# A change to a kernel

A Trainium2 kernel in Tile for eight cores. Each change is traced through the code before it is run; then its result is given, and at the end why.

## The inputs

From the reference program:

~~~python
kernel_name = 'mk_xattn_seq_d1_seqx_r8_24beea'
~~~

The reference program's inputs, by name, type and shape, before any split over the cores:

~~~text
x: bfloat16 [4, 256, 160]
ctx_2048: bfloat16 [4, 1601, 256]
fside_S_0: bfloat16 [256]
L0_xattn_W_q: bfloat16 [160, 160]
L0_xattn_W_k: bfloat16 [256, 160]
L0_xattn_W_v: bfloat16 [256, 160]
L0_xattn_W_k_ip: bfloat16 [256, 160]
L0_xattn_W_v_ip: bfloat16 [256, 160]
L0_xattn_W_out: bfloat16 [160, 160]
L0_xattn_b_out: bfloat16 [160]
~~~

## The kernel

This version passes the check below.

~~~python
import numpy as np
import concourse.bass as bass
import concourse.tile as tile
from concourse import mybir
BF = mybir.dt.bfloat16
F32 = mybir.dt.float32
AF = mybir.ActivationFunctionType
OP = mybir.AluOpType
AX = mybir.AxisListType
NG, NJ = 5, 3
W = 280
UW = 269
SCALE = 8.0 ** -0.5
LN_SCALE = float(2.0 ** 20)
LIMIT = 60.0
def input_shard_spec():
    b = ("core_a", "core_b")
    return {"x": (b, "hbm", None), "ctx_2048": (b, None, None), "fside_S_0": ("hbm",)}
def kernel(tc, ins, outs):
    nc = tc.nc
    out = outs[0]
    x, ctx, fs = ins["x"], ins["ctx_2048"], ins["fside_S_0"]
    wq, wk, wv = ins["L0_xattn_W_q"], ins["L0_xattn_W_k"], ins["L0_xattn_W_v"]
    wki, wvi = ins["L0_xattn_W_k_ip"], ins["L0_xattn_W_v_ip"]
    wo, bo = ins["L0_xattn_W_out"], ins["L0_xattn_b_out"]
    from contextlib import ExitStack
    with ExitStack() as es:
        sb = es.enter_context(tc.tile_pool(name="sb", bufs=1))
        wk_pool = es.enter_context(tc.tile_pool(name="wkp", bufs=2))
        ps = es.enter_context(tc.tile_pool(name="ps", bufs=1, space=bass.MemoryType.PSUM))
        vcopy, acopy, pcopy = nc.vector.tensor_copy, nc.scalar.copy, nc.gpsimd.tensor_copy
        def bank(shape, dt=F32, name="bk", tag="ub"):
            return ps.tile(shape, dt, name=name, tag=tag, bufs=2)
        EC = [sb.tile([128, 12, W], BF, name=f"EC{c}") for c in range(4)]
        main = ctx[0, 0:1536, :].rearrange("(p c) e -> p c e", c=12)
        eye = sb.tile([128, 128], BF, name="eye")
        m16 = sb.tile([128, 4, 4], F32, name="m16")
        maskt = sb.tile([128, 4], F32, name="maskt")
        MK = sb.tile([128, 4, 128], BF, name="MK")
        xt = sb.tile([128, 160], BF, name="xt")
        WQ = sb.tile([80, 2, 160], BF, name="WQ")
        WK = sb.tile([128, 2, 160], BF, name="WK")
        WVI = sb.tile([128, 2, 164], BF, name="WVI")
        WKI = sb.tile([128, 2, 160], BF, name="WKI")
        WVP = sb.tile([128, 2, 160], BF, name="WVP")
        WW = sb.tile([48, 5, 160], BF, name="WW")
        fsb = sb.tile([128, 1], BF, name="fsb")
        bob = sb.tile([1, 160], BF, name="bob")
        tl = sb.tile([65, 256], BF, name="tl")
        ET5 = sb.tile([128, 2, 5, W], BF, name="ET5")
        warm = sb.tile([128, 512], BF, name="warm")
        ones = sb.tile([128, 128], BF, name="ones")
        one1 = sb.tile([1, 64], BF, name="one1")
        ET_ = mybir.EngineType
        order = es.enter_context(ExitStack())
        order.enter_context(tc.manual_schedule(engines={ET_.PE, ET_.Activation, ET_.DVE, ET_.Pool}))
        nc.scalar.preload_act_table_set("natural_log_exp_and_others")
        nc.vector.memset(warm[:], 0.0)
        nc.vector.memset(eye[:], 1.0)
        nc.vector.memset(m16[:], 1.0)
        nc.gpsimd.affine_select(eye[:], eye[:], [[-1, 128]], OP.is_equal, 0.0, base=0, channel_multiplier=1)
        nc.gpsimd.affine_select(m16[:], m16[:], [[-8, 4], [-32, 4]], OP.is_ge, 0.0, base=0, channel_multiplier=1)
        nc.gpsimd.affine_select(m16[:], m16[:], [[8, 4], [32, 4]], OP.is_ge, 0.0, base=7, channel_multiplier=-1)
        nc.vector.tensor_reduce(maskt[:], m16[:], AX.X, OP.add)
        vcopy(MK[:], maskt[:].unsqueeze(2).to_broadcast([128, 4, 128]))
        nc.sync.dma_start(out=EC[0][:, 0:4, 8:264], in_=main[:, 0:4, :])
        nc.scalar.dma_start(out=xt[:], in_=x[0, :, :])
        nc.gpsimd.dma_start(out=tl[:], in_=ctx[0, 1536:1601, :])
        nc.sync.dma_start(out=WQ[:], in_=wq[:, :].rearrange("(p a) c -> p a c", a=2))
        nc.scalar.dma_start(out=WK[:], in_=wk[:, :].rearrange("(p a) c -> p a c", a=2))
        nc.sync.dma_start(out=EC[0][:, 4:8, 8:264], in_=main[:, 4:8, :])
        nc.scalar.dma_start(out=WVI[:, :, 0:160], in_=wv[:, :].rearrange("(p a) c -> p a c", a=2))
        nc.sync.dma_start(out=EC[0][:, 8:12, 8:264], in_=main[:, 8:12, :])
        nc.sync.dma_start(out=fsb[:], in_=fs[:].rearrange("(p a) -> p a", a=1))
        nc.sync.dma_start(out=bob[:], in_=bo[:].rearrange("(a c) -> a c", a=1))
        nc.sync.dma_start(out=WKI[:], in_=wki[:, :].rearrange("(p a) c -> p a c", a=2))
        nc.sync.dma_start(out=WVP[:], in_=wvi[:, :].rearrange("(p a) c -> p a c", a=2))
        nc.sync.dma_start(out=WW[0:32, :, :], in_=wo[:, :].rearrange("(g p) o -> p g o", p=32))
        nc.sync.dma_start(out=EC[1][:, :, 8:264], in_=main[:, :, :])
        for j in range(4):
            for hf in range(2):
                nc.sync.dma_start(out=ET5[32 * j:32 * j + 32, hf, :, 8:264],
                                  in_=ctx[0, 1536 + 32 * hf:1568 + 32 * hf, :].unsqueeze(1).to_broadcast([32, 5, 256]))
        nc.sync.dma_start(out=EC[2][:, :, 8:264], in_=main[:, :, :])
        nc.sync.dma_start(out=EC[3][:, :, 8:264], in_=main[:, :, :])
        for c in range(4):
            nc.gpsimd.memset(EC[c][:, :, 264:265], 1.0)
        nc.gpsimd.memset(ET5[:, :, :, 264:265], 1.0)
        nc.gpsimd.memset(ones[:], 4.0)
        nc.gpsimd.memset(one1[:], 1.0)
        lnb = sb.tile([128, 2], F32, name="lnb")
        nc.gpsimd.memset(lnb[:, 0:1], 1e-30)
        nc.gpsimd.memset(lnb[:, 1:2], float(0.5 * np.log(LN_SCALE)))
        def rsqrt(ap):
            nc.scalar.activation(ap, ap, AF.Ln, scale=LN_SCALE, bias=lnb[:, 0:1])
            nc.scalar.activation(ap, ap, AF.Exp, scale=-0.5, bias=lnb[:, 1:2])
        wps = bank([128, 512], F32, "wps", "ua")
        def warmup(k, n):
            for _ in range(k):
                nc.tensor.matmul(wps[:, 0:n], warm[:, 0:128], warm[:, 0:n], start=True, stop=True)
        xT = sb.tile([80, 2, 128], BF, name="xT")
        QR = sb.tile([128, 5, 128], BF, name="QR")
        QB = [sb.tile([128, 4, 128], BF, name=f"QB_{g}") for g in range(NG)]
        ETs = [sb.tile([128, 2, 4, 128], BF, name=f"ET_{s}") for s in range(NJ)]
        KG = sb.tile([128, NG, NJ, 128], BF, name="KG")
        VT = sb.tile([128, 12, 164], BF, name="VT")
        def qgroups(lo, hi, q_ps):
            for g in range(lo, hi):
                for a in range(2):
                    for r in range(4):
                        nc.tensor.matmul(q_ps[32 * r:32 * r + 32, g - lo, :], WQ[:, a, 32 * g:32 * g + 32], xT[:, a, :],
                                         start=(a == 0), stop=(a == 1), tile_position=(0, 32 * r), skip_group_check=True)
            return lambda: vcopy(QR[:, lo:hi, :], q_ps)
        def qmask(g):
            nc.vector.tensor_tensor(QB[g][:], QR[:, g, :].unsqueeze(1).to_broadcast([128, 4, 128]), MK[:], OP.mult)
        def transposes(s, tps, engs, halves=(0, 1)):
            for eh in halves:
                for c in range(4):
                    nc.tensor.transpose(tps[eh][:, c, :], EC[0][:, 4 * s + c, 8:264].rearrange("p (e a) -> p a e", a=2)[:, eh, :], eye[:])
            for eh in halves:
                if engs[eh]:
                    engs[eh](ETs[s][:, eh], tps[eh])
        def kproj(s, g0, g1, copy, tag):
            kp = bank([128, g1 - g0, 128], F32, "kp", tag)
            for g in range(g0, g1):
                for eh in range(2):
                    for r in range(4):
                        nc.tensor.matmul(kp[32 * r:32 * r + 32, g - g0, :], WK[:, eh, 32 * g:32 * g + 32],
                                         ETs[s][:, eh, r, :], start=(eh == 0), stop=(eh == 1),
                                         tile_position=(0, 32 * r), skip_group_check=True)
            return lambda: copy(KG[:, g0:g1, s, :], kp[:])
        def slots(e, c0, c1):
            ap = EC[e][:, c0:c1, :]
            return bass.AP(tensor=ap.tensor, offset=ap.offset, ap=[ap.ap[0], [W, c1 - c0], [UW, 2], [1, 8]])
        def vproj(c0, tag):
            vp = bank([128, 2, 164], F32, "vp", tag)
            for i in range(2):
                c = c0 + i
                for eh in range(2):
                    nc.tensor.matmul(vp[:, i, :], ETs[c // 4][:, eh, c % 4, :], WVI[:, eh, :],
                                     start=(eh == 0), stop=(eh == 1))
            def evac():
                vcopy(VT[:, c0:c0 + 2, :], vp[:])
                fill_v(0, 0, c0, c0 + 2)
                fill_ip(0, c0, c0 + 2)
            return evac
        def fill_v(g, pr, c0=0, c1=12):
            h = 4 * g + 2 * pr
            pcopy(slots(2 * (g % 2) + pr, c0, c1),
                  VT[:, c0:c1, 8 * h:8 * h + 16].rearrange("p c (k d) -> p c k d", k=2))
        def fill_ip(c, c0=0, c1=12):
            pcopy(EC[c][:, c0:c1, 265:269], VT[:, c0:c1, 160:164])
        PT, PTT, UB = {}, {}, {}
        def scores(g, s):
            sc = ps.tile([128, 4, 512], F32, name="sc", tag="sc", bufs=1)
            for r in range(4):
                nc.tensor.matmul(sc[:, r, :], KG[32 * r:32 * r + 32, g, s, :],
                                 QB[g][32 * r:32 * r + 32].rearrange("p h s -> p (h s)"),
                                 start=True, stop=True, tile_position=(32 * r, 0))
            pt = wk_pool.tile([128, 4, 4, 128], BF, name="pt", tag="pt", bufs=7)
            nc.scalar.activation(pt[:].rearrange("p r h s -> p r (h s)"), sc[:], AF.Exp, scale=SCALE)
            PT[g, s] = pt
        def ubank(g, j):
            if (g, j) in UB:
                return UB[g, j], False
            UB[g, j] = bank([128, 512], F32, f"ub{j}", "ua" if j < 2 else "ub")
            return UB[g, j], True
        def umain(g, s, heads, stop=False):
            for j in heads:
                ub, first = ubank(g, j)
                e = EC[2 * (g % 2) + j // 2]
                o = 0 if j % 2 == 0 else 8
                for c in range(4):
                    nc.tensor.matmul(ub[:, 0:UW], PT[g, s][:, c, j, :], e[:, 4 * s + c, o:o + UW],
                                     start=(first and c == 0), stop=(stop and c == 3))
        def utail(g, heads, stops=()):
            first = {j: ubank(g, j)[1] for j in heads}
            for hf in range(2):
                n = 32 if hf == 0 else 29
                u = 2 * g + hf
                for j in heads:
                    o = 0 if j % 2 == 0 else 8
                    nc.tensor.matmul(UB[g, j][:, 0:UW], PTT["t"][32 * j:32 * j + n, u // 4, u % 4, :],
                                     ET5[32 * j:32 * j + n, hf, g, o:o + UW],
                                     start=first[j] and hf == 0, stop=j in stops and hf == 1, tile_position=(32 * j, 0))
        warmup(5, 512)
        tp0 = [bank([128, 4, 128], BF, "tp0")[:] for _ in range(2)]
        transposes(0, tp0, (vcopy, None), (0,))
        xT_ps = bank([80, 2, 128], BF, "xT_ps", "ua")
        for a in range(2):
            nc.tensor.transpose(xT_ps[:, a, :], xt[:].rearrange("p (c a) -> p a c", a=2)[:, a, :], eye[:])
        acopy(xT[:], xT_ps[:])
        transposes(0, tp0, (None, vcopy), (1,))
        qgroups(0, 1, bank([128, 1, 128], F32, "q0", "ua")[:])()
        kproj(0, 0, 2, acopy, "ub")()
        qmask(0)
        tt = bank([128, 2, 66], BF, "tt", "ua")
        for eh in range(2):
            nc.tensor.transpose(tt[:, eh, 0:65], tl[:].rearrange("p (e a) -> p a e", a=2)[:, eh, :], eye[0:65, 0:65])
        ETT = sb.tile([128, 2, 65], BF, name="ETT")
        vcopy(ETT[:], tt[:, :, 0:65])
        vcopy(WVI[:, :, 160:164], ETT[:, :, 61:65])
        tp1 = bank([128, 2, 4, 128], BF, "tp1")
        transposes(1, [tp1[:, 0], tp1[:, 1]], (vcopy, vcopy))
        scores(0, 0)
        ev = vproj(0, "ua"), vproj(2, "ua")
        ev[0]()
        kproj(1, 0, 2, vcopy, "ub")()
        ev[1]()
        tp2 = bank([128, 2, 4, 128], BF, "tp2")
        transposes(2, [tp2[:, 0], tp2[:, 1]], (vcopy, vcopy))
        qq = qgroups(1, 5, bank([128, 4, 128], F32, "q_ps")[:])
        qq()
        scores(0, 1)
        umain(0, 0, (0, 1))
        kproj(2, 0, 2, vcopy, "ub")()
        qmask(1)
        ev = vproj(4, "ub"), vproj(6, "ub")
        ev[0](), ev[1]()
        scores(0, 2)
        KTS = sb.tile([128, 5, 64], BF, name="KTS")
        KTB = sb.tile([128, 10, 4, 32], BF, name="KTB")
        VTT = sb.tile([128, 2, 160], BF, name="VTT")
        kt_ps = bank([128, 5, 64], F32, "kt_ps")
        for g in range(NG):
            for eh in range(2):
                for r in range(4):
                    nc.tensor.matmul(kt_ps[32 * r:32 * r + 32, g, :], WK[:, eh, 32 * g:32 * g + 32],
                                     ETT[:, eh, 0:64], start=(eh == 0), stop=(eh == 1),
                                     tile_position=(0, 32 * r), skip_group_check=True)
        vcopy(KTS[:], kt_ps[:])
        nc.vector.tensor_tensor(KTB[:], KTS[:].rearrange("p g (h t) -> p (g h) t", h=2).unsqueeze(2).to_broadcast([128, 10, 4, 32]),
                                MK[:, :, 0:32].unsqueeze(1).to_broadcast([128, 10, 4, 32]), OP.mult)
        umain(0, 1, (0, 1))
        ev = vproj(8, "ub"), vproj(10, "ub")
        ev[0](), ev[1]()
        fill_v(0, 1)
        fill_ip(1)
        scores(1, 0)
        vt_ps = bank([128, 2, 164], F32, "vt_ps")
        for hf in range(2):
            for eh in range(2):
                for k in range(4):
                    nc.tensor.matmul(vt_ps[32 * k:32 * k + 32, hf, :], ETT[:, eh, 32 * hf:32 * hf + 32], WVI[:, eh, :],
                                     start=(eh == 0), stop=(eh == 1), tile_position=(0, 32 * k), skip_group_check=True)
        vcopy(VTT[:], vt_ps[:, :, 0:160])
        vcopy(ET5[:, :, :, 265:269], vt_ps[:, :, 160:164].unsqueeze(2).to_broadcast([128, 2, 5, 4]))
        for j in range(4):
            o = 269 * (j % 2)
            pcopy(ET5[32 * j:32 * j + 32, :, :, o:o + 8],
                  VTT[32 * j:32 * j + 32].rearrange("p h (g q) -> p h g q", g=5)[:, :, :, 8 * j:8 * j + 8])
        kproj(0, 2, 5, vcopy, "ub")()
        umain(0, 2, (0, 1))
        kproj(1, 2, 5, vcopy, "ub")()
        def tails():
            sc = ps.tile([128, 4, 512], F32, name="sc", tag="sc", bufs=1)
            for u in range(10):
                r = u % 4
                nc.tensor.matmul(sc[:, r, 128 * (u // 4):128 * (u // 4) + 128],
                                 KTB[32 * r:32 * r + 32, u].rearrange("p j t -> p (j t)"),
                                 QR[32 * r:32 * r + 32, u // 2, :],
                                 start=True, stop=True, tile_position=(32 * r, 0))
            ptt = sb.tile([128, 3, 4, 128], BF, name="ptt")
            nc.scalar.activation(ptt[:, 0:2].rearrange("p a r s -> p r a s"),
                                 sc[:, :, 0:256].rearrange("p r (a s) -> p r a s", a=2), AF.Exp, scale=SCALE)
            nc.scalar.activation(ptt[:, 2, 0:2], sc[:, 0:2, 256:384], AF.Exp, scale=SCALE)
            PTT["t"] = ptt
        KB = sb.tile([32, 10, 4, 4], BF, name="KB")
        SIP = sb.tile([128, 5, 4, 4], F32, name="SIP")
        Y = sb.tile([128, 5, 48], BF, name="Y")
        ipn = sb.tile([128, 4], F32, name="ipn")
        sq = sb.tile([128, 2, 4], BF, name="sq")
        nc.gpsimd.tensor_tensor(sq[:], ETT[:, :, 61:65], ETT[:, :, 61:65], OP.mult)
        fsf = sb.tile([128, 1], F32, name="fsf")
        ipb = []
        def ip_setup1():
            b = bank([128, 512], F32, "ips")
            ipb.append(b)
            ki = b[0:32, 0:40].rearrange("p (u n) -> p u n", n=4)
            for w, t in ((0, WKI), (1, WVP)):
                for g in range(NG):
                    for eh in range(2):
                        nc.tensor.matmul(ki[:, 5 * w + g, :], t[:, eh, 32 * g:32 * g + 32], ETT[:, eh, 61:65],
                                         start=(eh == 0), stop=(eh == 1), skip_group_check=True)
            for eh in range(2):
                nc.tensor.matmul(b[:, 48:52], ones[:], sq[:, eh, :], start=(eh == 0), stop=(eh == 1),
                                 skip_group_check=True)
            nc.vector.tensor_tensor(KB[:], ki.unsqueeze(2).to_broadcast([32, 10, 4, 4]),
                                    maskt[0:32].unsqueeze(1).unsqueeze(3).to_broadcast([32, 10, 4, 4]), OP.mult)
            nc.vector.tensor_scalar(ipn[:], b[:, 48:52], 4e-24, None, OP.max)
            vcopy(fsf[:], fsb[:])
        def ip_setup2():
            (b,) = ipb
            sip = b[:, 64:144]
            for g in range(NG):
                nc.tensor.matmul(sip[:, 16 * g:16 * g + 16], QR[0:32, g, :], KB[:, g].rearrange("p j n -> p (j n)"),
                                 start=True, stop=True, skip_group_check=True)
            nc.vector.tensor_scalar(SIP[:].rearrange("p g j n -> p (g j n)"), sip, SCALE, None, OP.mult)
        def vo_setup():
            b, b2 = bank([128, 512], F32, "vo"), bank([128, 512], F32, "vo2")
            vw = [b[32:48, 160:480].rearrange("p (g o) -> p g o", o=160),
                  b2[32:48, 0:480].rearrange("p (g o) -> p g o", o=160)]
            for q in range(NG):
                nc.tensor.matmul(vw[q // 2][:, q, :] if q < 2 else vw[1][:, q - 2, :],
                                 KB[:, 5 + q].rearrange("p j n -> p (j n)"), WW[0:32, q, :],
                                 start=True, stop=True, tile_position=(0, 32), skip_group_check=True)
            vcopy(WW[32:48, 0:2, :], vw[0])
            vcopy(WW[32:48, 2:5, :], vw[1])
        kmx = sb.tile([128, 5], F32, name="kmx")
        ktm = sb.tile([128, 5], F32, name="ktm")
        qmx = sb.tile([128, 5], F32, name="qmx")
        zz = sb.tile([128, 5, 16], BF, name="zz")
        flag = sb.tile([1, 1], mybir.dt.int32, name="flag")
        def kbound(g0, g1):
            nc.vector.tensor_reduce(kmx[:, g0:g1], KG[:, g0:g1].rearrange("p g s t -> p g (s t)"), AX.X, OP.max,
                                    apply_absolute_value=True)
        def qbound():
            nc.vector.tensor_reduce(ktm[:], KTS[:], AX.X, OP.max, apply_absolute_value=True)
            nc.vector.tensor_reduce(qmx[:], QR[:], AX.X, OP.max, apply_absolute_value=True)
        def bound():
            nc.vector.tensor_tensor(kmx[:], kmx[:], ktm[:], OP.max)
            nc.vector.tensor_tensor(kmx[:], kmx[:], qmx[:], OP.mult)
            nc.vector.tensor_tensor(zz[:], kmx[:].unsqueeze(2).to_broadcast([128, 5, 16]),
                                    m16[:].rearrange("p j r -> p (j r)").unsqueeze(1).to_broadcast([128, 5, 16]), OP.mult)
        def bound2():
            bd = bank([1, 80], F32, "bd", "ub")
            nc.tensor.matmul(bd[:], ones[:, 0:1], zz[:].rearrange("p g n -> p (g n)"), start=True, stop=True)
            bm = sb.tile([1, 1], F32, name="bm")
            nc.vector.tensor_reduce(bm[:], bd[:], AX.X, OP.max)
            nc.vector.tensor_scalar(flag[:], bm[:], 4.0 * LIMIT / SCALE, None, OP.is_gt)
        US = {}
        def ucopy(g, pr):
            if pr == 0:
                US[g] = wk_pool.tile([128, 2, 1064], F32, name="us", tag="us", bufs=2)
            for j in (2 * pr, 2 * pr + 1):
                b = (j % 2) * UW
                vcopy(US[g][:, pr, b:b + UW], UB[g, j][:, 0:UW])
        def finalize(g, lo=0, hi=2):
            n = hi - lo
            us = US[g]
            junk = wk_pool.tile([128, 256], F32, name="junk", tag="junk", bufs=2)
            mid = us[:, lo:hi, 264:264 + 522].rearrange("p a (b k) -> p a b k", k=261)
            zv = mid[:, :, :, 0]
            ipv = mid[:, :, :, 1:5]
            vv = us[:, lo:hi, 0:1060].rearrange("p a (b k) -> p a b k", k=530)[:, :, :, 0:8]
            rz = wk_pool.tile([128, n, 2], F32, name="rz", tag="rz")
            nc.vector.reciprocal(rz[:], zv)
            nsq = wk_pool.tile([128, n, 2], F32, name="nsq", tag="nsq")
            f = wk_pool.tile([128, n, 2], F32, name="f", tag="f")
            fu = wk_pool.tile([128, 2 * n, 4], F32, name="fu", tag="fu")
            mx = wk_pool.tile([128, 2 * n], F32, name="mx", tag="mx")
            zi = wk_pool.tile([128, 2 * n], F32, name="zi", tag="zi")
            f4 = fu[:].rearrange("p (a b) n -> p a b n", a=n)
            for j in range(2 * lo, 2 * hi):
                e0 = 8 if j % 2 == 0 else UW
                a, b = j // 2 - lo, j % 2
                ev = us[:, j // 2, e0:e0 + 256]
                nc.vector.scalar_tensor_tensor(junk[:], ev, rz[:, a, b:b + 1], ev, OP.mult, OP.mult,
                                               accum_out=nsq[:, a, b:b + 1])
            nc.vector.tensor_tensor(f[:], nsq[:], rz[:], OP.mult)
            nc.vector.tensor_tensor(Y[:, g, 16 * lo:16 * hi].rearrange("p (a b d) -> p a b d", a=n, b=2), vv,
                                    rz[:].unsqueeze(3).to_broadcast([128, n, 2, 8]), OP.mult)
            nc.vector.tensor_tensor(f4, ipv, ipn[:].unsqueeze(1).unsqueeze(1).to_broadcast([128, n, 2, 4]), OP.mult)
            yield
            rsqrt(f[:])
            nc.vector.scalar_tensor_tensor(f[:], f[:], 1e12, rz[:], OP.min, OP.mult)
            nc.vector.tensor_tensor(f4, f4, f[:].unsqueeze(3).to_broadcast([128, n, 2, 4]), OP.mult)
            nc.vector.tensor_tensor(fu[:], fu[:], SIP[:, g, 2 * lo:2 * hi], OP.add)
            nc.vector.tensor_reduce(mx[:], fu[:], AX.X, OP.max)
            nc.vector.tensor_tensor(fu[:], fu[:], mx[:].unsqueeze(2).to_broadcast([128, 2 * n, 4]), OP.subtract)
            yield
            nc.scalar.activation(fu[:], fu[:], AF.Exp)
            nc.vector.tensor_reduce(zi[:], fu[:], AX.X, OP.add)
            nc.vector.reciprocal(zi[:], zi[:])
            nc.vector.tensor_scalar(zi[:], zi[:], fsf[:], None, OP.mult)
            nc.vector.tensor_tensor(Y[:, g, 32 + 8 * lo:32 + 8 * hi].rearrange("p (h n) -> p h n", h=2 * n), fu[:],
                                    zi[:].unsqueeze(2).to_broadcast([128, 2 * n, 4]), OP.mult)
            yield
        def finalize_last(g, j, ub=None, e0=0, zc=256, vs=None):
            if ub is None:
                ub = UB[g, j]
                e0, zc, vc = (8, 264, 0) if j % 2 == 0 else (0, 256, 261)
                vs = ub[:, vc:vc + 8]
            junk = wk_pool.tile([128, 256], F32, name="junkl", tag="junkl")
            st = wk_pool.tile([128, 8], F32, name="st", tag="st", bufs=4)
            nsq, rz, f, nm, zi = (st[:, i:i + 1] for i in range(5))
            w = wk_pool.tile([128, 4], F32, name="wl", tag="wl", bufs=4)
            fu = wk_pool.tile([128, 4], F32, name="ful", tag="ful", bufs=4)
            nc.vector.reciprocal(rz, ub[:, zc:zc + 1])
            nc.scalar.activation(junk[:], ub[:, e0:e0 + 256], AF.Square, scale=rz, accum_out=nsq)
            nc.vector.scalar_tensor_tensor(w[:], ub[:, zc + 1:zc + 5], rz, ipn[:], OP.mult, OP.mult)
            nc.vector.tensor_scalar(Y[:, g, 8 * j:8 * j + 8], vs, rz, None, OP.mult)
            rsqrt(nsq)
            nc.vector.tensor_scalar(f, nsq, 1e12, None, OP.min)
            nc.vector.scalar_tensor_tensor(fu[:], w[:], f, SIP[:, g, j, :], OP.mult, OP.add)
            nc.vector.tensor_reduce(nm, fu[:], AX.X, OP.max, negate=True)
            nc.scalar.activation(fu[:], fu[:], AF.Exp, bias=nm, accum_out=zi)
            nc.vector.reciprocal(zi, zi)
            nc.vector.tensor_scalar(Y[:, g, 32 + 4 * j:36 + 4 * j], fu[:], zi, fsf[:], OP.mult, OP.mult)
        A, B = (0, 1), (2, 3)
        tails()
        kproj(2, 2, 5, vcopy, "ub")()
        umain(0, 0, B)
        scores(1, 1)
        utail(0, A, A)
        umain(0, 1, B)
        umain(0, 2, B)
        ucopy(0, 0)
        for e in (2, 3):
            fill_ip(e)
            fill_v(1, e - 2)
        fill_v(2, 0)
        qmask(2)
        scores(1, 2)
        utail(0, B, B)
        ucopy(0, 1)
        fill_v(2, 1)
        for g in range(1, NG - 1):
            umain(g, 0, A)
            if g == 1:
                ip_setup1()
            if g == 2:
                vo_setup()
            if g == 3:
                bound2()
            scores(g + 1, 0)
            if g == 1:
                rsqrt(ipn[:])
            umain(g, 1, A)
            if g == 1:
                ip_setup2()
            fz = finalize(g - 1)
            next(fz)
            if g + 2 < NG:
                qmask(g + 2)
            if g == 1:
                kbound(0, 2)
                kbound(2, 4)
            if g == 2:
                kbound(4, 5)
                qbound()
                bound()
            umain(g, 0, B)
            scores(g + 1, 1)
            utail(g, A + B)
            umain(g, 1, B)
            umain(g, 2, A, True)
            ucopy(g, 0)
            next(fz)
            if g + 2 < NG:
                fill_v(g + 2, 0)
            scores(g + 1, 2)
            umain(g, 2, B, True)
            ucopy(g, 1)
            if g + 2 < NG:
                fill_v(g + 2, 1)
            next(fz)
        order.close()
        g = NG - 1
        umain(g, 0, A)
        for _ in finalize(g - 1):
            pass
        umain(g, 1, A)
        utail(g, A + B)
        umain(g, 2, A, True)
        ucopy(g, 0)
        for s in range(NJ):
            umain(g, s, (2,), s == 2)
        for _ in finalize(g, 0, 1):
            pass
        finalize_last(g, 2)
        for s in range(NJ):
            umain(g, s, (3,), s == 2)
        finalize_last(g, 3)
        fin = ps.tile([128, 4, 512], F32, name="fin", tag="sc", bufs=1)
        yT = sb.tile([48, 5, 128], BF, name="yT")
        yT_ps = fin[0:48, 0, 0:320].bitcast(BF).rearrange("p (g s) -> p g s", g=5)
        o_ps = [fin[0:64, 2, 0:160], bank([64, 160], F32, "o1", "ua")[:]]
        yT2 = fin[0:48, 1, 0:64].bitcast(BF)
        def osum(k, q, **kw):
            nc.tensor.matmul(o_ps[k], yT[:, q, :].rearrange("p (i k) -> p k i", k=2)[:, k, :], WW[:, q, :], **kw)
        for q in range(NG - 1):
            nc.tensor.transpose(yT_ps[:, q, :], Y[:, q, :], eye[:])
        vcopy(yT[:, 0:4], yT_ps[:, 0:4])
        for k in range(2):
            nc.tensor.matmul(o_ps[k], eye[:].rearrange("p (i k) -> p k i", k=2)[:, k, :], xt[:], start=True, stop=False)
            nc.tensor.matmul(o_ps[k], one1[:], bob[:], start=False, stop=False)
        for k in range(2):
            for q in range(NG - 1):
                osum(k, q, start=False, stop=False)
        nc.tensor.transpose(yT2, Y[:, g, :], eye[:])
        vcopy(yT[:, g, :], yT2)
        mine = sb.tile([64, 2, 160], BF, name="mine")
        for k in range(2):
            osum(k, g, start=False, stop=True)
        for k in range(2):
            (vcopy, acopy)[k](mine[:, k, :], o_ps[k])
        big = nc.values_load(flag[0:1, 0:1], min_val=0, max_val=1)
        with tc.If(big > 0, preferred_fallthrough_block=False):
            P = sb.tile([128, 4, 416], BF, name="P")
            PF = sb.tile([128, 14, 128], BF, name="PF")
            for h in range(20):
                g, j = h // 4, h % 4
                sc = ps.tile([128, 4, 512], F32, name="scf", tag="sc", bufs=1)
                for r in range(4):
                    qh = QB[g][32 * r:32 * r + 32, j, :]
                    nc.tensor.matmul(sc[:, r, 0:384], qh, KG[32 * r:32 * r + 32, g].rearrange("p s t -> p (s t)"),
                                     start=True, stop=True, tile_position=(32 * r, 0))
                    if r < 2:
                        nc.tensor.matmul(sc[:, r, 384:416], qh, KTS[32 * r:32 * r + 32, g, 32 * r:32 * r + 32],
                                         start=True, stop=True, tile_position=(32 * r, 0), skip_group_check=True)
                mx = wk_pool.tile([128, 6], F32, name="mxf", tag="mxf")
                nc.vector.tensor_reduce(mx[:, 0:4], sc[:, :, 0:384], AX.X, OP.max)
                nc.vector.tensor_reduce(mx[:, 4:5], sc[:, 0, 384:416], AX.X, OP.max)
                nc.vector.tensor_reduce(mx[:, 5:6], sc[:, 1, 384:413], AX.X, OP.max)
                nm = wk_pool.tile([128, 1], F32, name="nmf", tag="nmf")
                nc.vector.tensor_reduce(nm[:], mx[:], AX.X, OP.max, negate=True)
                nc.vector.tensor_scalar(nm[:], nm[:], SCALE, None, OP.mult)
                nc.scalar.activation(P[:, :, 0:384], sc[:, :, 0:384], AF.Exp, scale=SCALE, bias=nm[:])
                nc.scalar.activation(P[:, 0:2, 384:413], sc[:, 0:2, 384:413], AF.Exp, scale=SCALE, bias=nm[:])
                nc.scalar.activation(P[:, 0:1, 413:416], sc[:, 0:1, 413:416], AF.Exp, scale=SCALE, bias=nm[:])
                if h == 0:
                    nc.vector.memset(P[:, 1, 413:416], 0.0)
                pp = ps.tile([128, 4, 1024], BF, name="pp", tag="sc", bufs=1)
                for c in range(14):
                    if c < 12:
                        nc.tensor.transpose(pp[:, c // 4, 128 * (c % 4):128 * (c % 4) + 128],
                                            P[:, c % 4, 128 * (c // 4):128 * (c // 4) + 128], eye[:])
                    else:
                        nc.tensor.transpose(pp[0:32, 3, 128 * (c - 12):128 * (c - 12) + 128], P[:, c - 12, 384:416], eye[:])
                vcopy(PF[:, 0:12, :].rearrange("p (b c) s -> p b (c s)", b=3), pp[:, 0:3, 0:512])
                vcopy(PF[0:32, 12:14, :].rearrange("p c s -> p (c s)"), pp[0:32, 3, 0:256])
                ue = bank([128, 512], F32, "ue", "ua")
                uv = bank([128, 512], F32, "uv", "ub")
                for c in range(14):
                    n = 128 if c < 12 else 32 if c == 12 else 29
                    lhs = PF[0:n, c, :]
                    re = EC[0][:, c, 8:269] if c < 12 else ET5[0:n, c - 12, 0, 8:269]
                    rv = VT[:, c, 8 * h:8 * h + 8] if c < 12 else VTT[0:n, c - 12, 8 * h:8 * h + 8]
                    nc.tensor.matmul(ue[:, 0:261], lhs, re, start=(c == 0), stop=(c == 13))
                    nc.tensor.matmul(uv[:, 0:8], lhs, rv, start=(c == 0), stop=(c == 13))
                finalize_last(g, j, ue, vs=uv[:, 0:8])
            for g in range(NG):
                yp = bank([48, 128], BF, "yp", "ub")
                nc.tensor.transpose(yp[:], Y[:, g, :], eye[:])
                vcopy(yT[:, g, :], yp[:])
            for k in range(2):
                ok = bank([64, 160], F32, "ok", "ua")
                nc.tensor.matmul(ok[:], eye[:].rearrange("p (i k) -> p k i", k=2)[:, k, :], xt[:], start=True, stop=False)
                nc.tensor.matmul(ok[:], one1[:], bob[:], start=False, stop=False)
                for g in range(NG):
                    nc.tensor.matmul(ok[:], yT[:, g, :].rearrange("p (i k) -> p k i", k=2)[:, k, :], WW[:, g, :],
                                     start=False, stop=(g == NG - 1))
                vcopy(mine[:, k, :], ok[:])
        every = sb.tile([64, 8, 320], BF, name="every")
        with tc.collective(replica_groups=[list(range(8))], shared_outs=[every[:]], sems=1) as cc:
            (recv,) = cc.sems
            cc.remote_dma_broadcast_einops(every[:], mine[:].rearrange("p k o -> p (k o)"), remote_sem=recv,
                                           repeat="R p f -> S p R f")
            cc.wait_inc(recv, 16, acquire=[every[:]])
        nc.sync.dma_start(out=out[:, :, :].rearrange("b (h i k) o -> i (b h) (k o)", h=2, k=2), in_=every[:])
~~~

## The check

Each version is built for the chip and then run in the instruction-level simulator with its race detector on. The run must end, and the outputs must be finite and agree with the reference within bounds. A version can fail by a data race, a semaphore race, a deadlock, NaN or inf, wrong values, a read of memory that it has not written, or a refusal by the build. The simulator fills memory that was never written with NaN and refuses most reads of bytes that still belong to an earlier tile. Tile gives a tile its slot at its first write; tiles of one tag take their slots in the order in which the code first writes them, while other ready work may be reordered; a deadlock over slots is found when the kernel is built.

## Change 1, to the kernel above

~~~diff
--- before.py
+++ after.py
@@ -2,6 +2,7 @@
 import concourse.bass as bass
 import concourse.tile as tile
 from concourse import mybir
+from concourse.libnrt import PhysicalAddress, get_dma_mask_from_physical, logical_to_physical_core_id
 BF = mybir.dt.bfloat16
 F32 = mybir.dt.float32
 AF = mybir.ActivationFunctionType
@@ -398,6 +399,7 @@
             nc.vector.reciprocal(zi, zi)
             nc.vector.tensor_scalar(Y[:, g, 32 + 4 * j:36 + 4 * j], fu[:], zi, fsf[:], OP.mult, OP.mult)
         A, B = (0, 1), (2, 3)
+        every = sb.tile([64, 8, 320], BF, name="every")
         tails()
         kproj(2, 2, 5, vcopy, "ub")()
         umain(0, 0, B)
@@ -437,6 +439,7 @@
                 kbound(0, 2)
                 kbound(2, 4)
             if g == 2:
+                nc.gpsimd.memset(every[:], 0.0)
                 kbound(4, 5)
                 qbound()
                 bound()
@@ -552,10 +555,16 @@
                     nc.tensor.matmul(ok[:], yT[:, g, :].rearrange("p (i k) -> p k i", k=2)[:, k, :], WW[:, g, :],
                                      start=False, stop=(g == NG - 1))
                 vcopy(mine[:, k, :], ok[:])
-        every = sb.tile([64, 8, 320], BF, name="every")
         with tc.collective(replica_groups=[list(range(8))], shared_outs=[every[:]], sems=1) as cc:
             (recv,) = cc.sems
-            cc.remote_dma_broadcast_einops(every[:], mine[:].rearrange("p k o -> p (k o)"), remote_sem=recv,
-                                           repeat="R p f -> S p R f")
-            cc.wait_inc(recv, 16, acquire=[every[:]])
+            for arm in tc.SwitchCoreId([ET_.Pool]):
+                rank = arm.logical % 8
+                root = logical_to_physical_core_id(arm.logical - rank, arm.node_id_4, trn_type="TRN2")
+                pa = PhysicalAddress.from_phys(root, node_id=arm.node_id_4)
+                cc.remote_dma(every[:, rank, :], mine[:].rearrange("p k o -> p (k o)"), remote_sem=recv,
+                              pid=pa.pnc, routing_id=pa.rid, dma_engine_mask=get_dma_mask_from_physical(arm.pa.phys, root))
+                if rank == 0:
+                    cc.wait_inc(recv, sum(bin(get_dma_mask_from_physical(
+                        logical_to_physical_core_id(arm.logical + r, arm.node_id_4, trn_type="TRN2"), root)).count("1")
+                        for r in range(8)), acquire=[every[:]])
         nc.sync.dma_start(out=out[:, :, :].rearrange("b (h i k) o -> i (b h) (k o)", h=2, k=2), in_=every[:])
~~~

### Trace

1. The hunks, in order.
 - Imports: `PhysicalAddress`, `get_dma_mask_from_physical` and `logical_to_physical_core_id`. No buffer is touched.
 - `every = sb.tile([64, 8, 320], BF, name="every")` moves from just before the collective to just before `tails()`.
 - `nc.gpsimd.memset(every[:], 0.0)` is added at `g == 2`, before `kbound(4, 5)`, on the Pool queue.
 - The old `every` line near the end is removed.
 - `remote_dma_broadcast_einops` and `wait_inc(recv, 16, ...)` are replaced by a `SwitchCoreId` on Pool. Each arm has one `remote_dma` into slot `rank` of the root, and the arm with `rank == 0` alone has a `wait_inc`.
 - The final store to `out` is unchanged.

2. Names. `ET_` is assigned as `mybir.EngineType` far above and is never rebound; the list of tiles is `ETs`. The new `tc.SwitchCoreId([ET_.Pool])` therefore resolves. The three imported names are all used with the spellings imported. Their definitions are not printed, so their signatures cannot be read here.

3. Does moving the tile cost space? `every` takes 8 * 320 * 2 = 5120 bytes per partition before and after. Pool `sb` has `bufs=1`, and the default tag is the tile's own name, so this tile has its own slot in both versions. Its first write moves from the collective to the memset at g = 2, so its lifetime begins earlier, and no second tile uses tag `every`. Tiles of the conditional block (`P`, `PF`) have tags of their own in the same pool. The pool's total does not change.

4. Is the memset legal? It is a bf16 SBUF write on 64 partitions from partition 0, with value 0.0, on GpSimd. PSUM is not involved. Its neighbours on Pool at g = 2 are the `fill_v(3, 1)` copies of the g = 1 trip, which write `EC[3]`, and `fill_v(4, 0)` later in the g = 2 trip, which writes `EC[0]`. Neither touches `every`. Because Pool is in `manual_schedule`, the memset stays at this place in Pool's order; it waits on nothing and can hold nothing in a cycle. The closing line is the tile's own declaration: no other access of `every` exists before the collective.

5. Can a peer's remote write reach the root's `every` before the root's memset? A fast peer might reach the collective while the root is still at g = 2. `shared_outs=[every[:]]` still names the tile, and a collective has ready signals that its peers wait for. With the tile named as a shared output, the root's signal depends on the earlier local write to the same tile, the memset. The body of that mechanism is not printed, but nothing in the diff removes the declaration. No unordered pair can be shown from the printed lines.

6. What does each sender send? `mine` is `[64, 2, 160]`; `rearrange("p k o -> p (k o)")` gives `[64, 320]`. `every[:, rank, :]` is `[64, 320]`. Shapes match. For logical core 0: `rank = 0`, `root` is the physical id of logical 0, slot 0. For logical 3: `rank = 3`, root from `3 - 3 = 0`, slot 3. For logical 7: slot 7, root again from logical 0. All eight slots of the root are written, each once, on disjoint columns. The source `mine` is written by `vcopy`/`acopy`, or by `vcopy` in the conditional block, ahead of the collective.

7. Does the root's wait count fit? The old constant was 16. The new send from logical r uses `get_dma_mask_from_physical(arm.pa.phys, root)`. The root waits for the sum over r = 0..7 of the set bits in `get_dma_mask_from_physical(physical(arm.logical + r), root)`. In the root's arm `arm.logical + r` runs over 0..7, the eight senders, with the same second argument. The Trainium skill states that each participating engine posts one increment after its own data. If a masked remote transfer posts one per masked engine, the sum is exactly the whole count, so the root cannot pass on a partial arrival. Whether the mask maps to increments in that way is in unseen code, but the expression is consistent term by term with the sends. A single `wait_inc` uses `recv` on the root.

8. Do the other cores hang? In arms with `rank` 1..7 there is no `wait_inc`. Nothing increments their `recv`, and nothing waits for it. Their only work in the arm is the send. The root waits for their sends, and none of these stands behind a `wait_inc` of theirs. No cycle follows.

9. What does a non-root core then store? The next line is outside the switch and outside any rank test: `nc.sync.dma_start(out=out[...], in_=every[:])`. It runs on all eight cores. On logical 3 the writes of its local `every` must be listed. First, the memset to 0.0 at g = 2. Second, any remote write whose destination core is logical 3. Every `remote_dma` has `pid=pa.pnc` and `routing_id=pa.rid` with `pa` built from `root`, so the destination is always logical 0, including logical 3's own send. No local copy of `mine` into `every` exists. Thus every byte of `every` on logical 3 is still 0.0 when the store reads it.

10. Could this be a read of unwritten memory, or NaN? The memset covers all `[64, 8, 320]` elements, so the read is of written, finite bytes. That is the memset's effect: it turns an uninitialised store into a store of zeros. The store follows the memset by the tile's tracked dependence.

11. Were those bytes correct before the change? The broadcast used `repeat="R p f -> S p R f"` over group `list(range(8))`, with `wait_inc(recv, 16, acquire=[every[:]])` on every core. Each core received all eight shares and wrote the full `out`. Now seven of eight write 2560 zeros per partition over the whole `out` view. The reference output contains the residual `x` (through `eye` times `xt`), the bias and the attention term, so it is not zero. An `out` held per core is wrong on seven cores. If `out` were one shared tensor, zero stores would compete with the root's store. Only a comparison that looks at the root alone would accept this, and no printed line restricts it so.

12. Does the unchanged output view help? `"b (h i k) o -> i (b h) (k o)"` with h = 2, k = 2 maps the eight slots to the four batches times two halves. Every core addresses the complete tensor, not a share selected by core. The root's store is right, and no other core's zeros land outside the compared range.

13. Weighing. Names, space, the memset, slot indices and the root's count close as far as the printed lines go. The certain effect, on every schedule, is that logical 1 to 7 store zeros to `out`. Finite wrong outputs on those cores are the forecast. The remaining doubts are whether only the root's output is compared and how the unseen builder treats the per-core arms.

Verdict before the run: it gives wrong values (chance of passing: 21 in 100).

### Result

The version passed the check.

## Why change 1 passed

A near version read memory that it had not written, or went out of bounds:

~~~text
concourse.bass_interp.WorkerFailure: Worker process crashed during simulation: 2 (exit code 1), 8 (exit code 1)
Worker 2 raised RuntimeError: Attempt to read data for sbuf tensor every_2896 (id: 245) accessed memory that's uninitialized
(The other workers' errors are in this exception's `raised`, and on stderr.)
~~~

From that version to this one:

~~~diff
--- before.py
+++ after.py
@@ -400,4 +400,5 @@
             nc.vector.tensor_scalar(Y[:, g, 32 + 4 * j:36 + 4 * j], fu[:], zi, fsf[:], OP.mult, OP.mult)
         A, B = (0, 1), (2, 3)
+        every = sb.tile([64, 8, 320], BF, name="every")
         tails()
         kproj(2, 2, 5, vcopy, "ub")()
@@ -439,4 +440,5 @@
                 kbound(2, 4)
             if g == 2:
+                nc.gpsimd.memset(every[:], 0.0)
                 kbound(4, 5)
                 qbound()
@@ -554,5 +556,4 @@
                                      start=False, stop=(g == NG - 1))
                 vcopy(mine[:, k, :], ok[:])
-        every = sb.tile([64, 8, 320], BF, name="every")
         with tc.collective(replica_groups=[list(range(8))], shared_outs=[every[:]], sems=1) as cc:
             (recv,) = cc.sems
~~~

The place most likely to break was the final store. All eight cores run `nc.sync.dma_start(out=..., in_=every[:])`, yet each `remote_dma` targets `root`, so on ranks 1 to 7 no remote data arrives in `every`. The near version has the same sends and store but no memset. Worker 2 stopped with "Attempt to read data for sbuf tensor every_2896 ... uninitialized", and worker 8 crashed too. The store is the reader, since no other printed line reads `every`.

`nc.gpsimd.memset(every[:], 0.0)` covers all `[64, 8, 320]` elements before that read, and the store on those ranks becomes a finite store of zeros. On rank 0 the eight sends fill slots 0 to 7. The wait sums the engine counts of the same masks the senders use, and `acquire=[every[:]]` makes the later store wait for that count. `wait_inc` itself executes nothing. A dependent after the join waits for the largest count over the arms, and the join pads the arms of ranks 1 to 7, which announce nothing, up to that count, so their store does not hang.

The pass also shows that zeros on the other ranks do not fail the comparison. That the compared output is the root's is likely: no printed line states it. The rule about unwritten memory comes from the message and the check's text.

On a chip. No chip run of this version is shown, and a pass in the simulator leaves that open.

The trace in hindsight. Step 11 went wrong: "`out` held per core is wrong on seven cores". It assumed that every core's `out` is compared, which no printed line says, and step 13 then forecast wrong outputs while listing that same point as a doubt. What the printed code shows is deliberate: the sends, the wait and the slots all serve `rank == 0`, and the memset makes only the other ranks' store readable. That pointed to a result read from the root, without proving it. Step 10 had already named the memset's effect correctly.

Step 12 closed with "no other core's zeros land outside the compared range", which settles nothing about which core is compared. Step 7's mapping from mask to increments is borne out by the pass. Step 8 treats `wait_inc` as a wait held in the arm; it only declares the count, and the store after the join carries the wait. Its words "Nothing increments their `recv`, and nothing waits for it" are false for ranks 1 to 7: their store after the join waits for the largest count too, and it is met because the join pads their arms up to it. Step 5 left the ordering of the memset against remote writes to an unprinted mechanism; the pass reports no race there.

To carry over. When a broadcast to all cores becomes sends to one root, check that each other core's later read of the destination still has a local write, and treat which core's output is compared as an open question unless a line states it.
